# A change to a kernel

A Trainium2 kernel in Tile. Each change is traced through the code before it is run; then its result is given, and at the end why.

## The inputs

From the reference program:

~~~python
kernel_name = 'mk_seq_postln_d2_jaxref_r4_7ae0bc'
~~~

The reference program's inputs, by name, type and shape:

~~~text
L0_attn_x: float32 [2, 1024, 512]
L0_attn_cos: float32 [1024, 32]
L0_attn_sin: float32 [1024, 32]
L0_attn_Wq: float32 [512, 512]
L0_attn_Wk: float32 [512, 512]
L0_attn_Wv: float32 [512, 512]
L0_attn_Wo: float32 [512, 512]
L0_ffn_gate_up_packed: int32 [2816, 64]
L0_ffn_gate_up_scales: float16 [4, 2816]
L0_ffn_down_packed: int32 [512, 176]
L0_ffn_down_scales: float16 [11, 512]
L1_attn_Wq: float32 [32, 512]
L1_attn_Wk: float32 [32, 512]
L1_attn_Wog: float32 [512, 512]
L1_attn_Wig: float32 [512, 512]
L1_attn_Wo: float32 [512, 512]
L1_attn_g_norm_w: float32 [512]
L1_ffn_router_weight: float32 [512]
L1_ffn_router_bias: float32 [1]
L1_ffn_w1: float32 [512, 2048]
L1_ffn_b1: float32 [2048]
L1_ffn_w2: float32 [2048, 512]
L1_ffn_b2: float32 [512]
~~~

## The kernel

This version passes the check below. Lines that stand in the diff are not repeated here, as marked.

~~~python
from contextlib import ExitStack
import numpy as np
import concourse.bass as bass
import concourse.tile as tile
from concourse import mybir
from concourse._compat import with_exitstack
F32 = mybir.dt.float32
F32R = mybir.dt.float32r
F16 = mybir.dt.float16
BF16 = mybir.dt.bfloat16
I32 = mybir.dt.int32
AF = mybir.ActivationFunctionType
ALU = mybir.AluOpType
AX = mybir.AxisListType
PSUM = bass.MemoryType.PSUM
DRAM = bass.MemoryType.DRAM
P = 128
B, T, C = 2, 1024, 512
NB = 4
KC = C // P
I_FF = 1408
NI = I_FF // P
DFF = 2048
NF = DFF // P
TOPK = 512
ROW = C + 4
CH = 64
FG = 2 * NI
CODE = -(1 << 31) + 0x0E000000
UNIT = 2.0**14
def _constants():
    t = np.arange(P)
    tt, ii = t[:, None], t[None, :]
    same = (tt // CH) == (ii // CH)
    mid = (ii // CH) * CH + CH // 2 - 1
    e1 = np.where(same & (tt > mid) & (tt <= ii), 1.0, 0.0)
    e1 -= np.where(same & (tt > ii) & (tt <= mid), 1.0, 0.0)
    e2 = np.where(ii < CH, (tt > ii) & (tt < CH), (tt >= CH) & (tt <= ii)) * 1.0
    e3 = (tt <= ii) * 1.0
    parts = {
        "ident": np.eye(P),
        "cm": -np.concatenate([e1, -e1, e2, e3], axis=1),
        "suf": -1.0 * (tt > ii),
        "caus": same & (tt <= ii),
        "tril": ii < tt,
# ... lines 46 to 54 stand in the diff
        at[name] = (n, a.shape[1])
        n += a.shape[1]
    table = np.concatenate([np.asarray(a, np.float32) for a in parts.values()], axis=1)
    shift = (28 - 4 * (t % 8)).astype(np.int32)[:, None]
    return table, at, shift
_TABLE, _AT, _SHIFT = _constants()
@with_exitstack
def body(ctx: ExitStack, tc: tile.TileContext, a: dict, out: bass.AP):
    nc = tc.nc
    cpool = ctx.enter_context(tc.tile_pool(name="const", bufs=1))
    xpool = ctx.enter_context(tc.tile_pool(name="x", bufs=1))
    xtp = ctx.enter_context(tc.tile_pool(name="xT", bufs=3))
    wpool = ctx.enter_context(tc.tile_pool(name="w", bufs=1))
    sp = ctx.enter_context(tc.tile_pool(name="small", bufs=3))
    pmm = ctx.enter_context(tc.tile_pool(name="pmm", bufs=4, space=PSUM))
    pacc = ctx.enter_context(tc.tile_pool(name="pacc", bufs=4, space=PSUM))
    dram = ctx.enter_context(tc.tile_pool(name="dram", bufs=1, space=DRAM))
    def mm_bank(name):
        return pmm.tile([P, 512], F32, tag="mm", name=name)
    def acc_bank(name):
        return pacc.tile([P, 512], F32, tag="acc", name=name)
    table = cpool.tile([P, _TABLE.shape[1]], F32, name="table")
    nc.scalar.dma_start(out=table, in_=a["table"])
    def const(name):
# ... lines 79 to 86 stand in the diff
        nc.gpsimd.tensor_copy(
            x_row[blk][:, :, C:], const("place")[:, 4 * blk : 4 * blk + 4].unsqueeze(2).to_broadcast([P, 4, ROW - C])
        )
    def load_w(dst, name):
        nc.sync.dma_start(out=dst, in_=a[name].rearrange("(k p) o -> p k o", p=P))
    def load_xT(blk):
        t = xtp.tile([P, KC, 512], F32, tag="xT", name=f"x0T{blk}")
        nc.sync.dma_start(
            out=t, in_=a["xT"][:, blk * 512 : (blk + 1) * 512].rearrange("(k p) t -> p k t", p=P)
        )
        return t
    load_w(Wk, "WkT")
    xT = {0: load_xT(0)}
    load_w(Wv, "WvT")
    xT[1] = load_xT(1)
    load_w(Wq, "WqT")
    load_w(Wo, "WoT")
    for blk in range(NB):
        nc.scalar.dma_start(
            out=x_t[blk], in_=a["x"][blk * 512 : (blk + 1) * 512, :].rearrange("(c p) d -> p c d", p=P)
        )
    shift = cpool.tile([P, 1], I32, name="shift")
    nc.scalar.dma_start(out=shift, in_=a["shift"])
    gw = cpool.tile([P, KC], F32, name="gw")
    nc.scalar.dma_start(out=gw, in_=a["gw"])
    b1 = cpool.tile([P, NF], F32, name="b1")
    nc.scalar.dma_start(out=b1, in_=a["b1"])
    rw = cpool.tile([P, C], F32, name="rw")
    nc.scalar.dma_start(out=rw, in_=a["rw"].to_broadcast([P, C]))
    b2 = cpool.tile([P, C], F32, name="b2")
    nc.scalar.dma_start(out=b2, in_=a["b2"].to_broadcast([P, C]))
    rb = cpool.tile([P, 1], F32, name="rb")
    nc.scalar.dma_start(out=rb, in_=a["rb"].to_broadcast([P, 1]))
# ... lines 120 to 132 stand in the diff
        nc.vector.bn_aggr(mv, st)
    def transposed(x, name):
        pt = mm_bank(name)
        for k in range(KC):
            nc.tensor.transpose(pt[:, k * P : (k + 1) * P], x[:, k * P : (k + 1) * P], ident)
        return pt
    def transpose_block(blk, name):
        t = xtp.tile([P, KC, 512], F32, tag="xT", name=name)
        for i in range(4):
            pt = transposed(x_t[blk][:, i], f"{name}p")
            nc.scalar.copy(t[:, :, i * P : (i + 1) * P], pt.rearrange("p (k t) -> p k t", k=KC))
        return t
    def split_block(blk, name, pool):
        hi = xtp.tile([P, KC, 512], F32R, tag="xT", name=f"{name}h")
        lo = pool.tile([P, KC, 512], F32R, tag="lo", name=f"{name}l")
        for i in range(4):
            pt = transposed(x_t[blk][:, i], f"{name}p").rearrange("p (k t) -> p k t", k=KC)
            cut = slice(i * P, (i + 1) * P)
            nc.scalar.copy(hi[:, :, cut], pt)
            nc.vector.tensor_sub(lo[:, :, cut], pt, hi[:, :, cut].bitcast(F32))
        return hi, lo
    def project(ps, lhs, w, start=True, stop=True):
        for k in range(KC):
            nc.tensor.matmul(ps, lhs[:, k], w[:, k], start=start and k == 0, stop=stop and k == KC - 1)
    fp4 = ctx.enter_context(ExitStack())
    wfp4 = fp4.enter_context(tc.tile_pool(name="wfp4", bufs=1))
    wgu = wfp4.tile([P, KC, 2 * I_FF], F32R, name="wgu")
    wdn = wfp4.tile([P, NI, C], F32, name="wdn")
    gus = wfp4.tile([KC * FG, P], F16, name="gus")
    nc.scalar.dma_start(out=gus, in_=a["gus"].rearrange("k (f p) -> (k f) p", p=P))
    s1 = ctx.enter_context(ExitStack())
    wk = s1.enter_context(tc.tile_pool(name="s1", bufs=2))
    dq = s1.enter_context(tc.tile_pool(name="dq", bufs=2))
    def unpack(dst, packed, scales, n):
        pk = dq.tile([P, 704], I32, tag="pk", name="pk")[:, :n]
        src = bass.AP(packed.tensor, packed.offset, [packed.ap[0], (0, 8), packed.ap[1]])
        nc.sync.dma_start(out=pk, in_=src)
        nc.vector.tensor_scalar(pk, pk, shift, 3, ALU.logical_shift_left, ALU.arith_shift_right)
        nc.vector.tensor_scalar(pk, pk, CODE, None, ALU.bitwise_and)
        half = pk.bitcast(F16).rearrange("p (n two) -> p n two", two=2)[:, :, 1]
        if scales is None:
            nc.gpsimd.tensor_scalar(dst, half, UNIT, None, ALU.mult)
        else:
            sc = dq.tile([P, C], F16, tag="sc", name="sc")[:, :n]
            nc.sync.dma_start(out=sc, in_=scales.to_broadcast([P, n]))
            nc.vector.scalar_tensor_tensor(dst, half, UNIT, sc, ALU.mult, ALU.mult)
    def unpacking():
        n = 704
        for j in range(2 * I_FF // n):
            cut = slice(j * n, (j + 1) * n)
            for g in range(KC):
                yield wgu[:, g, cut], a["gu"][16 * g : 16 * (g + 1), cut], None, n
        for g in range(NI):
            yield wdn[:, g], a["dn"][16 * g : 16 * (g + 1), :], a["dns"][g : g + 1, :], C
    to_unpack = unpacking()
    def unpack_some(n):
        for _ in range(n):
            job = next(to_unpack, None)
            if job is not None:
                unpack(*job)
    def elu1(dst, ps):
        e = wk.tile([P, C], F32, tag="e", name="e")
        nc.vector.tensor_scalar_min(e, ps, 0.0)
        nc.scalar.activation(e, e, AF.Exp)
        nc.vector.scalar_tensor_tensor(dst, ps, 0.0, e, ALU.max, ALU.add)
    for b in range(B):
        kv = [acc_bank(f"kv{b}_{c}") for c in range(KC)]
        pending = None
        def add_kv(i, k, v):
            for c in range(KC):
                nc.tensor.matmul(
                    kv[c][:, : P + 1], k[:, c * P : (c + 1) * P], v[:, c], start=i == 0, stop=i == 7
                )
        for i in range(8):
            lhs = xT[2 * b + i // 4][:, :, (i % 4) * P : (i % 4 + 1) * P]
            kp, vp = mm_bank("kp"), mm_bank("vp")
            project(kp, lhs, Wk)
            project(vp, lhs, Wv)
            if pending is not None:
                add_kv(*pending)
            k = wk.tile([P, C], F32, tag="k", name="k")
            elu1(k, kp)
            v = wk.tile([P, KC, P + 1], F32, tag="v", name="v")
            nc.gpsimd.memset(v[:, :, P : P + 1], 1.0)
            nc.scalar.copy(v[:, :, :P], vp.rearrange("p (c e) -> p c e", c=KC))
            pending = (i, k, v)
            unpack_some(1)
        add_kv(*pending)
        kvm = wk.tile([P, KC, P + 4], F32, tag="kvm", name="kvm", bufs=1)
        heads = const("heads")
        for c in range(KC):
            nc.vector.tensor_mul(kvm[:, c, :P], kv[c][:, :P], heads[:, :P])
            nc.vector.tensor_scalar_mul(kvm[:, c, P:], heads[:, P:], kv[c][:, P : P + 1])
        for j in range(2):
            blk = 2 * b + j
            qT = []
            for c in range(KC):
                qp = mm_bank("qp")
                for k in range(KC):
                    nc.tensor.matmul(
                        qp, Wq[:, k, c * P : (c + 1) * P], xT[blk][:, k], start=k == 0, stop=k == KC - 1
                    )
                q = wk.tile([P, 512], F32, tag="q", name="q", bufs=4)
                elu1(q, qp)
                qT.append(q)
            if blk < 2:
                xT[blk + 2] = load_xT(blk + 2)
            mv = sp.tile([P, 4, 2], F32, tag="mv", name="mv")
            for i in range(4):
                oz = wk.tile([P, KC, 4, 32], F32, tag="oz", name="oz")
                for h in range(2):
                    num = mm_bank("num")[:, : 2 * (P + 4)].rearrange("p (c e) -> p c e", c=2)
                    for c in range(2):
                        nc.tensor.matmul(
                            num[:, c], qT[2 * h + c][:, i * P : (i + 1) * P], kvm[:, 2 * h + c], start=True, stop=True
                        )
                    z = sp.tile([P, 2, 4], F32, tag="z", name="z")
                    nc.vector.tensor_scalar_add(z, num[:, :, P:], 1e-6)
                    nc.vector.reciprocal(z, z)
                    nc.vector.tensor_mul(
                        oz[:, 2 * h : 2 * h + 2],
                        num[:, :, :P].rearrange("p c (h e) -> p c h e", h=4),
                        z.unsqueeze(3).to_broadcast([P, 2, 4, 32]),
                    )
                pt = transposed(oz.rearrange("p c h e -> p (c h e)"), "ozT")
                oT = wk.tile([P, KC, P], F32, tag="oT", name="oT")
                nc.scalar.copy(oT.rearrange("p k t -> p (k t)"), pt)
                ao = acc_bank("ao")
                project(ao, oT, Wo)
                x = x_t[blk][:, i]
                nc.vector.tensor_add(x, ao, x)
                row_stats(mv[:, i], x)
                unpack_some(1)
# ... lines 266 to 273 stand in the diff
        pg = mm_bank("pg")
        nc.tensor.transpose(pg[:, : KC * FG], sg, ident[: KC * FG, : KC * FG])
        scale = wk2.tile([P, KC * FG], F32, name="scale", bufs=1)
        nc.scalar.copy(scale, pg[:, : KC * FG])
        def scaled_sum(f, parts, name):
            acc = wk2.tile([P, 512], F32, tag=name, name=name)
            for k in range(KC):
                ps = mm_bank(f"{name}p")
                for x in parts:
                    nc.tensor.matmul(
                        ps, wgu[:, k, f * P : (f + 1) * P], x[:, k], start=x is parts[0], stop=x is parts[1]
                    )
                s = scale[:, k * FG + f : k * FG + f + 1]
                if k == 0:
                    nc.scalar.activation(acc, ps, AF.Copy, scale=s)
                else:
                    nc.vector.scalar_tensor_tensor(acc, ps, s, acc, ALU.mult, ALU.add)
            return acc
        for blk in range(NB):
            parts = split_block(blk, "x1T", wk2)
            yp = [acc_bank(f"yp{i}") for i in range(4)]
            pending = None
            def add_y(f, h, part):
                for i in part:
                    nc.tensor.matmul(yp[i], h[:, i * P : (i + 1) * P], wdn[:, f], start=f == 0, stop=f == NI - 1)
            for f in range(NI):
                gate = scaled_sum(f, parts, "gate")
                if pending is not None:
                    add_y(*pending, (0, 1))
                up = scaled_sum(NI + f, parts, "up")
                if pending is not None:
                    add_y(*pending, (2, 3))
                g = wk2.tile([P, 512], F32, tag="g", name="g")
                nc.scalar.activation(g, gate, AF.Silu)
                h = wk2.tile([P, 512], F32, tag="h2", name="h", bufs=3)
                nc.vector.tensor_mul(h, up, g)
                pending = (f, h)
            add_y(*pending, range(4))
            ms = sp.tile([P, 4], F32, tag="ms", name="ms")
# ... lines 313 to 320 stand in the diff
                nc.vector.scalar_tensor_tensor(x, yp[i], ms[:, i : i + 1], x, ALU.mult, ALU.add)
                row_stats(mv[:, i], x)
# ... lines 323 to 476 stand in the diff
                )
            nc.vector.tensor_scalar(
                cmp[:, i * P :], row[:, i * P :], col, None, ALU.is_gt, ALU.add, accum_out=cnt[:, i, 1:2]
            )
            nc.vector.scalar_tensor_tensor(
                cmp[:, :P], row[:, i * P : (i + 1) * P], col, const("tril"), ALU.is_equal, ALU.mult,
                accum_out=cnt[:, i, 2:3],
            )
        rank = sp.tile([P, 8], F32, tag="rank", name="rank")
        nc.vector.tensor_reduce(rank, cnt, AX.X, ALU.add)
        nc.vector.tensor_copy(index[b], rank)
        for i in range(8):
            nc.gpsimd.indirect_dma_start(
                out=picked[b][:, :],
                out_offset=bass.IndirectOffsetOnAxis(ap=index[b][:, i : i + 1], axis=0),
                in_=x_row[2 * b + i // 4][:, i % 4],
                in_offset=None,
# ... lines 494 to 516 stand in the diff
        pending = []
        def add_y(i, f, h):
            nc.tensor.matmul(yp[i], h[:, i * P : (i + 1) * P], w2[:, f], start=f == 0, stop=f == NF - 1)
        for f in range(NF):
            hp = mm_bank("hp")
            for k in range(KC):
                nc.tensor.matmul(hp, w1[:, k, f * P : (f + 1) * P], xsT[:, k], start=k == 0, stop=k == KC - 1)
            if len(pending) == 2:
# ... lines 525 to 570 stand in the diff
    def get(name):
        return np.asarray(inputs[name])
    def turned(name):
        return np.ascontiguousarray(get(name).T)
    x = get("L0_attn_x").reshape(B * T, C)
    arrays = {
        "x": np.ascontiguousarray(x),
        "xT": np.ascontiguousarray(x.T),
        "WqT": turned("L0_attn_Wq"),
        "WkT": turned("L0_attn_Wk"),
        "WvT": turned("L0_attn_Wv"),
        "WoT": turned("L0_attn_Wo"),
        "gu": turned("L0_ffn_gate_up_packed"),
        "gus": np.ascontiguousarray(get("L0_ffn_gate_up_scales")),
        "dn": turned("L0_ffn_down_packed"),
        "dns": np.ascontiguousarray(get("L0_ffn_down_scales")),
        "W1qT": turned("L1_attn_Wq"),
        "W1kT": turned("L1_attn_Wk"),
        "WogT": turned("L1_attn_Wog"),
        "WigT": turned("L1_attn_Wig"),
        "W1oT": turned("L1_attn_Wo"),
        "gw": np.ascontiguousarray(get("L1_attn_g_norm_w").reshape(KC, P).T),
        "rw": get("L1_ffn_router_weight").reshape(1, C),
        "rb": get("L1_ffn_router_bias").reshape(1, 1),
        "w1": np.ascontiguousarray(get("L1_ffn_w1")),
        "b1": np.ascontiguousarray(get("L1_ffn_b1").reshape(NF, P).T),
        "w2": np.ascontiguousarray(get("L1_ffn_w2")),
        "b2": get("L1_ffn_b2").reshape(1, C),
        "table": _TABLE,
        "shift": _SHIFT,
    }
    nc = bacc.Bacc("TRN2", target_bir_lowering=False, num_devices=1)
    aps = {
        name: nc.dram_tensor(f"in_{name}", v.shape, mybir.dt.from_np(v.dtype), kind="ExternalInput").ap()
        for name, v in arrays.items()
    }
    out = nc.dram_tensor("out", (B * T, C), F32, kind="ExternalOutput").ap()
    with tile.TileContext(nc) as tc:
        body(tc, aps, out)
    r = run_bass_kernel_spmd(nc, [{f"in_{name}": v for name, v in arrays.items()}], core_ids=[0])
    return r.results[0]["out"].reshape(B, T, C)
~~~

## The check

Each version is built for the chip and then run in the instruction-level simulator with its race detector on. The run must end, and the outputs must be finite and agree with the reference within bounds. A version can fail by a data race, a semaphore race, a deadlock, NaN or inf, wrong values, a read of memory that it has not written, or a refusal by the build. The simulator fills memory that was never written with NaN and refuses most reads of bytes that still belong to an earlier tile. Tile gives a tile its slot at its first write; tiles of one tag take their slots in the order in which the code first writes them, while other ready work may be reordered; a deadlock over slots is found when the kernel is built.

## Change 1, to the kernel above

~~~diff
--- before.py
+++ after.py
@@ -46,9 +46,8 @@
         "heads": np.concatenate([(tt // 32) == (ii // 32), (tt // 32) == np.arange(4)[None, :]], axis=1),
         "one": np.ones((P, 1)),
         "place": tt + P * np.arange(4 * NB)[None, :],
-        "eps5": np.full((P, 1), 1e-5),
-        "eps6": np.full((P, 1), 1e-6),
-        "eps5q": np.full((P, 1), 1e-5 / 4),
+        "mhalf": np.full((P, 4), -0.5),
+        "quads": (tt % 32) == (ii % 32),
     }
     at, n = {}, 0
     for name, a in parts.items():
@@ -79,8 +78,9 @@
         at, n = _AT[name]
         return table[:, at : at + n]
     ident = const("ident")
-    wa0 = wpool.tile([P, 4, KC, C], F32, tag="A", name="wa0")
-    Wq, Wk, Wv, Wo = (wa0[:, i] for i in range(4))
+    def place_w(i, name):
+        return wpool.tile([P, KC, C], F32, tag=f"A{i}", name=name)
+    Wq, Wk, Wv, Wo = (place_w(i, name) for i, name in enumerate(("Wq", "Wk", "Wv", "Wo")))
     x_row = [xpool.tile([P, 4, ROW], F32, tag=f"x{i}", name=f"x{i}") for i in range(NB)]
     x_t = [x[:, :, :C] for x in x_row]
     for blk in range(NB):
@@ -120,13 +120,16 @@
     wqk = cpool.tile([P, KC, 64], F32, name="wqk")
     nc.scalar.dma_start(out=wqk[:, :, 0:32], in_=a["W1qT"].rearrange("(k p) o -> p k o", p=P))
     nc.scalar.dma_start(out=wqk[:, :, 32:64], in_=a["W1kT"].rearrange("(k p) o -> p k o", p=P))
-    def layernorm(x, mv, eps="eps5"):
+    def layernorm(x, mv, eps=1e-5):
         n = x.shape[1]
         rs = sp.tile([P, 4], F32, tag="rs", name="rs")
-        nc.scalar.activation(rs[:, :n], mv[:, :, 1], AF.Sqrt, bias=const(eps))
-        nc.vector.reciprocal(rs[:, :n], rs[:, :n])
+        nc.vector.tensor_scalar_add(rs[:, :n], mv[:, :, 1], eps)
+        nc.gpsimd.tensor_tensor(rs[:, :n], rs[:, :n], const("mhalf")[:, :n], ALU.pow)
         for i in range(n):
             nc.vector.tensor_scalar(x[:, i], x[:, i], mv[:, i, 0:1], rs[:, i : i + 1], ALU.subtract, ALU.mult)
+    def inverse_rms(ms, eps):
+        nc.vector.tensor_scalar(ms, ms, 1.0 / C, eps, ALU.mult, ALU.add)
+        nc.gpsimd.tensor_tensor(ms, ms, const("mhalf"), ALU.pow)
     def row_stats(mv, x):
         st = sp.tile([P, 6], F32, tag="st", name="st")
         nc.vector.bn_stats(st, x)
@@ -266,8 +269,10 @@
             layernorm(x_t[blk], mv)
     unpack_some(1000)
     s1.close()
-    w1 = wpool.tile([P, KC, DFF], F32, tag="A", name="w1")
-    nc.sync.dma_start(out=w1, in_=a["w1"].rearrange("(k p) f -> p k f", p=P))
+    Wog, Wig, W1o = (place_w(i, name) for i, name in enumerate(("Wog", "Wig", "W1o")))
+    load_w(Wig, "WigT")
+    load_w(Wog, "WogT")
+    load_w(W1o, "W1oT")
     with tc.tile_pool(name="s2", bufs=2) as wk2:
         sg = wk2.tile([KC * FG, P], F32, name="sg", bufs=1)
         nc.vector.tensor_copy(sg, gus)
@@ -313,8 +318,7 @@
             for i in range(4):
                 sq = wk2.tile([P, C], F32, tag="sq", name="sq")
                 nc.scalar.activation(sq, yp[i], AF.Square, accum_out=ms[:, i : i + 1])
-            nc.scalar.activation(ms, ms, AF.Sqrt, bias=const("eps6"), scale=1.0 / C)
-            nc.vector.reciprocal(ms, ms)
+            inverse_rms(ms, 1e-6)
             mv = sp.tile([P, 4, 2], F32, tag="mv", name="mv")
             for i in range(4):
                 x = x_t[blk][:, i]
@@ -323,154 +327,175 @@
             layernorm(x_t[blk], mv)
     fp4.close()
     w34 = ctx.enter_context(tc.tile_pool(name="w34", bufs=1))
-    wa1 = w34.tile([P, 3, KC, C], F32, name="wa1")
-    for i, name in enumerate(("WogT", "WigT", "W1oT")):
-        load_w(wa1[:, i], name)
-    Wog, Wig, W1o = (wa1[:, i] for i in range(3))
+    w1 = w34.tile([P, KC, DFF], F32, name="w1")
+    nc.sync.dma_start(out=w1, in_=a["w1"].rearrange("(k p) f -> p k f", p=P))
     w2 = w34.tile([P, NF, C], F32, name="w2")
     nc.sync.dma_start(out=w2, in_=a["w2"].rearrange("(f p) d -> p f d", p=P))
+    wk = ctx.enter_context(tc.tile_pool(name="s34", bufs=1))
     picked = [dram.tile([TOPK, ROW], F32, name=f"picked{b}") for b in range(B)]
     score = [cpool.tile([P, 8], F32, name=f"score{b}") for b in range(B)]
     index = [cpool.tile([P, 8], I32, name=f"index{b}") for b in range(B)]
-    def gla(b, wk):
-        xT = [transpose_block(2 * b + g, "x2T") for g in range(2)]
-        lp = mm_bank("lp")
-        for i in range(8):
+    xT, oT, uT, tri, state, inv = {}, {}, {}, {}, {}, {}
+    def turn(blk):
+        xT[blk] = transpose_block(blk, "x2T")
+    class Gates:
+        def __init__(self, b):
+            lp = mm_bank("lp")
+            for i in range(8):
+                for k in range(KC):
+                    nc.tensor.matmul(
+                        lp[:, i * 64 : (i + 1) * 64],
+                        xT[2 * b + i // 4][:, k, (i % 4) * P : (i % 4 + 1) * P],
+                        wqk[:, k],
+                        start=k == 0,
+                        stop=k == KC - 1,
+                    )
+            lg = lp.rearrange("p (i d) -> p i d", d=64)
+            q, k, l, e = (wk.tile([P, 8, 32], F32, tag=n, name=n) for n in ("q3", "k3", "l3", "e3"))
+            kd = wk.tile([P, 8, 4, 32], F32, tag="kd", name="kd")
+            self.q, self.k, self.l, self.kd = q, k, l, kd
+            nc.scalar.activation(k, lg[:, :, 32:], AF.Exp, scale=-1.0)
+            nc.vector.tensor_scalar_add(k, k, 1.0)
+            nc.vector.reciprocal(k, k)
+            nc.scalar.activation(l, k, AF.Exp)
+            nc.scalar.activation(l, l, AF.Ln, bias=const("one"))
+            red = sp.tile([P, 8], F32, tag="red", name="red")
+            nc.vector.tensor_reduce(red, lg[:, :, :32], AX.X, ALU.max)
+            nc.vector.tensor_sub(q, lg[:, :, :32], red.unsqueeze(2).to_broadcast([P, 8, 32]))
+            nc.scalar.activation(q, q, AF.Exp)
+            den = sp.tile([P, 8], F32, tag="den", name="den")
+            nc.vector.tensor_reduce(den, q, AX.X, ALU.add)
+            nc.vector.reciprocal(den, den)
+            nc.vector.tensor_mul(q, q, den.unsqueeze(2).to_broadcast([P, 8, 32]))
+            ep = mm_bank("ep")
+            nc.tensor.matmul(ep[:, :256], const("suf"), l.rearrange("p i d -> p (i d)"), start=True, stop=True)
+            nc.scalar.activation(e.rearrange("p i d -> p (i d)"), ep[:, :256], AF.Exp)
+            nc.vector.tensor_mul(
+                kd, e.unsqueeze(2).to_broadcast([P, 8, 4, 32]), k.unsqueeze(2).to_broadcast([P, 8, 4, 32])
+            )
+    def scores(blk, gates):
+        part = slice(4 * (blk % 2), 4 * (blk % 2) + 4)
+        def flat(x):
+            return x[:, part].rearrange("p i d -> p (i d)")
+        cp = mm_bank("cp")
+        nc.tensor.matmul(cp, flat(gates.l), const("cm"), start=True, stop=True)
+        ex = wk.tile([P, 512], F32, tag="ex", name="ex")
+        nc.scalar.activation(ex, cp, AF.Exp)
+        tp = mm_bank("tp")
+        nc.tensor.transpose(tp[:, :P], flat(gates.q), ident)
+        nc.tensor.transpose(tp[:, P : 2 * P], flat(gates.k), ident)
+        qp, kp = tp[:, :P], tp[:, P : 2 * P]
+        qm, km, qk = (wk.tile([P, P], F32, tag=n, name=n) for n in ("qm", "km", "qk"))
+        qi = wk.tile([P, 4, P], F32, tag="qi", name="qi")
+        nc.vector.tensor_mul(qm, qp, ex[:, :P])
+        nc.vector.tensor_mul(km, kp, ex[:, P : 2 * P])
+        nc.vector.tensor_mul(qk[:, :CH], kp[:, :CH], ex[:, 256 : 256 + CH])
+        nc.vector.tensor_mul(qk[:, CH:], qp[:, CH:], ex[:, 256 + CH : 384])
+        for i in range(4):
+            own = const("heads")[:, P + i : P + i + 1]
+            nc.vector.scalar_tensor_tensor(qi[:, i], qp, own, ex[:, 384:], ALU.mult, ALU.mult)
+        A = wk.tile([P, 4, P], F32, tag="A3", name="A3")
+        for i in range(4):
+            rows = slice(32 * i, 32 * i + 32)
+            sc = mm_bank("sc")
+            nc.tensor.matmul(sc[:, :P], km[rows], qm[rows], start=True, stop=True)
+            nc.tensor.matmul(sc[:CH, P : P + CH], qk[rows, :CH], qk[rows, CH:], start=True, stop=True)
+            nc.vector.tensor_mul(A[:, i], sc[:, :P], const("caus"))
+            nc.vector.tensor_copy(A[:CH, i, CH:], sc[:CH, P : P + CH])
+        tri[blk] = A, qi
+        own = sp.tile([P, 4], F32, tag="own", name="own")
+        nc.vector.tensor_scalar_mul(own, const("heads")[:, P:], ex[:, 511:512])
+        dp = mm_bank("dp")
+        nc.tensor.matmul(dp[:, :4], const("quads"), own, start=True, stop=True)
+        decay = sp.tile([P, 4], F32, tag="decay", name="decay")
+        nc.vector.tensor_copy(decay, dp[:, :4])
+        for i in range(4):
+            t = 4 * (blk % 2) + i
+            if t == 7:
+                continue
+            up = mm_bank("up3")
+            nc.tensor.matmul(up, gates.kd[:, t].rearrange("p r d -> p (r d)"), x_t[blk][:, i], start=True, stop=True)
+            S = wk.tile([P, C], F32, tag="S", name="S", bufs=4)
+            if t == 0:
+                nc.vector.tensor_copy(S, up)
+            else:
+                nc.vector.scalar_tensor_tensor(S, state[blk // 2, t], decay[:, i : i + 1], up, ALU.mult, ALU.add)
+            state[blk // 2, t + 1] = S
+    def attend(blk):
+        A, qi = tri[blk]
+        o = oT[blk] = wk.tile([P, KC, 512], F32, tag="oT", name="oT")
+        sum2 = wk.tile([P, 512], F32, tag="sum2", name="sum2")
+        for c in range(KC):
+            op = mm_bank("op")
+            cut = slice(c * P, (c + 1) * P)
+            for i in range(4):
+                S = state.get((blk // 2, 4 * (blk % 2) + i))
+                oi = op[:, i * P : (i + 1) * P]
+                nc.tensor.matmul(oi, x_t[blk][:, i, cut], A[:, i], start=True, stop=S is None)
+                if S is not None:
+                    nc.tensor.matmul(oi, S[:, cut], qi[:, i], start=False, stop=True)
+            nc.scalar.copy(o[:, c], op)
+            if c == 0:
+                nc.scalar.activation(sum2, op, AF.Square)
+            else:
+                sq = wk.tile([P, 512], F32, tag="junk", name="sq", bufs=2)
+                nc.scalar.activation(sq, op, AF.Square)
+                nc.gpsimd.tensor_add(sum2, sum2, sq)
+        return sum2
+    def rms(blk, sum2):
+        mp = mm_bank("mp")
+        for i in range(4):
+            nc.tensor.matmul(mp[:, i : i + 1], sum2[:, i * P : (i + 1) * P], const("one"), start=True, stop=True)
+        ms = inv[blk] = sp.tile([P, 4], F32, tag="ms3", name="ms3")
+        nc.vector.tensor_scalar(ms, mp[:, :4], 1.0 / C, 1e-5, ALU.mult, ALU.add)
+        nc.gpsimd.tensor_tensor(ms, ms, const("mhalf"), ALU.pow)
+    banks = {}
+    def gate(blk, m, first=True, last=True):
+        cut = slice(m * P, (m + 1) * P)
+        if first:
+            go = banks[m] = acc_bank("go")
             for k in range(KC):
-                nc.tensor.matmul(
-                    lp[:, i * 64 : (i + 1) * 64],
-                    xT[i // 4][:, k, (i % 4) * P : (i % 4 + 1) * P],
-                    wqk[:, k],
-                    start=k == 0,
-                    stop=k == KC - 1,
-                )
-        lg = lp.rearrange("p (i d) -> p i d", d=64)
-        q = wk.tile([P, 8, 32], F32, tag="q3", name="q3", bufs=1)
-        k = wk.tile([P, 8, 32], F32, tag="k3", name="k3", bufs=1)
-        l = wk.tile([P, 8, 32], F32, tag="l3", name="l3", bufs=1)
-        red = sp.tile([P, 8], F32, tag="red", name="red")
-        nc.vector.tensor_reduce(red, lg[:, :, :32], AX.X, ALU.max)
-        nc.vector.tensor_sub(q, lg[:, :, :32], red.unsqueeze(2).to_broadcast([P, 8, 32]))
-        nc.scalar.activation(k, lg[:, :, 32:], AF.Sigmoid)
-        nc.scalar.activation(q, q, AF.Exp)
-        nc.scalar.activation(l, k, AF.Exp)
-        nc.scalar.activation(l, l, AF.Ln, bias=const("one"))
-        den = sp.tile([P, 8], F32, tag="den", name="den")
-        nc.vector.tensor_reduce(den, q, AX.X, ALU.add)
-        nc.vector.reciprocal(den, den)
-        nc.vector.tensor_mul(q, q, den.unsqueeze(2).to_broadcast([P, 8, 32]))
-        ep = mm_bank("ep")
-        nc.tensor.matmul(ep[:, :256], const("suf"), l.rearrange("p i d -> p (i d)"), start=True, stop=True)
-        ks = wk.tile([P, 8, 32], F32, tag="ks", name="ks", bufs=1)
-        nc.scalar.activation(ks.rearrange("p i d -> p (i d)"), ep[:, :256], AF.Exp)
-        nc.vector.tensor_mul(ks, ks, k)
-        kd = wk.tile([P, 8, 4, 32], F32, tag="kd", name="kd", bufs=1)
-        nc.gpsimd.tensor_copy(kd, ks.unsqueeze(2).to_broadcast([P, 8, 4, 32]))
-        l4 = wk.tile([P, 8, 4, 32], F32, tag="l4", name="l4", bufs=1)
-        nc.gpsimd.tensor_copy(l4, l.unsqueeze(2).to_broadcast([P, 8, 4, 32]))
-        dp = mm_bank("dp")
-        for i in range(8):
-            nc.tensor.matmul(
-                dp[:, i : i + 1], l4[:, i].rearrange("p r d -> p (r d)"), const("one"), start=True, stop=True
+                nc.tensor.matmul(go, Wig[:, k, cut], xT[blk][:, k], start=k == 0, stop=False)
+        if last:
+            go = banks.pop(m)
+            for k in range(KC):
+                nc.tensor.matmul(go, Wog[:, k, cut], oT[blk][:, k], start=False, stop=k == KC - 1)
+            if m == 0:
+                uT[blk] = place_w(3, "uT")
+            sil = wk.tile([P, 512], F32, tag="sil", name="sil", bufs=2)
+            nc.scalar.activation(sil, go, AF.Silu)
+            nc.vector.scalar_tensor_tensor(uT[blk][:, m], oT[blk][:, m], gw[:, m : m + 1], sil, ALU.mult, ALU.mult)
+    def finish(blk):
+        mv = sp.tile([P, 4, 2], F32, tag="mv", name="mv")
+        for i in range(4):
+            ao = acc_bank("ao3")
+            project(ao, uT[blk][:, :, i * P : (i + 1) * P], W1o)
+            x = x_t[blk][:, i]
+            nc.vector.scalar_tensor_tensor(x, ao, inv[blk][:, i : i + 1], x, ALU.mult, ALU.add)
+            row_stats(mv[:, i], x)
+        layernorm(x_t[blk], mv)
+        b, g = blk // 2, blk % 2
+        for i in range(4):
+            junk = wk.tile([P, C], F32, tag="junk", name="junk", bufs=2)
+            nc.vector.scalar_tensor_tensor(
+                junk, x_t[blk][:, i], 1.0, rw, ALU.mult, ALU.mult, accum_out=score[b][:, 4 * g + i : 4 * g + i + 1]
             )
-        decay = sp.tile([P, 8], F32, tag="decay", name="decay")
-        nc.scalar.activation(decay, dp[:, :8], AF.Exp, scale=-1.0)
-        S = None
-        for g in range(2):
-            blk = 2 * b + g
-            part = slice(4 * g, 4 * g + 4)
-            def flat(x):
-                return x[:, part].rearrange("p i d -> p (i d)")
-            cp = mm_bank("cp")
-            nc.tensor.matmul(cp, flat(l), const("cm"), start=True, stop=True)
-            ex = wk.tile([P, 512], F32, tag="ex", name="ex", bufs=1)
-            nc.scalar.activation(ex, cp, AF.Exp)
-            tp = mm_bank("tp")
-            nc.tensor.transpose(tp[:, :P], flat(q), ident)
-            nc.tensor.transpose(tp[:, P : 2 * P], flat(k), ident)
-            qp, kp = tp[:, :P], tp[:, P : 2 * P]
-            qm = wk.tile([P, P], F32, tag="qm", name="qm")
-            km = wk.tile([P, P], F32, tag="km", name="km")
-            qk = wk.tile([P, P], F32, tag="qk", name="qk")
-            qi = wk.tile([P, P], F32, tag="qi", name="qi")
-            nc.vector.tensor_mul(qm, qp, ex[:, :P])
-            nc.vector.tensor_mul(km, kp, ex[:, P : 2 * P])
-            nc.vector.tensor_mul(qk[:, :CH], kp[:, :CH], ex[:, 256 : 256 + CH])
-            nc.vector.tensor_mul(qk[:, CH:], qp[:, CH:], ex[:, 256 + CH : 384])
-            nc.vector.tensor_mul(qi, qp, ex[:, 384:])
-            o = wk.tile([P, 4, C], F32, tag="o", name="o", bufs=1)
-            ms = sp.tile([P, 4], F32, tag="ms", name="ms3")
-            for i in range(4):
-                t = 4 * g + i
-                v = x_t[blk][:, i]
-                rows = slice(32 * i, 32 * i + 32)
-                sc = mm_bank("sc")
-                nc.tensor.matmul(sc[:, :P], km[rows], qm[rows], start=True, stop=True)
-                nc.tensor.matmul(sc[:CH, P : P + CH], qk[rows, :CH], qk[rows, CH:], start=True, stop=True)
-                A = wk.tile([P, P], F32, tag="A3", name="A3")
-                nc.vector.tensor_mul(A, sc[:, :P], const("caus"))
-                nc.vector.tensor_copy(A[:CH, CH:], sc[:CH, P : P + CH])
-                op = acc_bank("op")
-                if S is not None:
-                    nc.tensor.matmul(op, qi[rows], S[rows], start=True, stop=False)
-                nc.tensor.matmul(op, A, v, start=S is None, stop=True)
-                if t < 7:
-                    up = mm_bank("up3")
-                    nc.tensor.matmul(up, kd[:, t].rearrange("p r d -> p (r d)"), v, start=True, stop=True)
-                    Sn = wk.tile([P, C], F32, tag="S", name="S")
-                    if S is None:
-                        nc.vector.tensor_copy(Sn, up)
-                    else:
-                        nc.vector.scalar_tensor_tensor(Sn, S, decay[:, t : t + 1], up, ALU.mult, ALU.add)
-                    S = Sn
-                nc.scalar.copy(o[:, i], op)
-                sq = wk.tile([P, C], F32, tag="sq3", name="sq3")
-                nc.scalar.activation(sq, op, AF.Square, accum_out=ms[:, i : i + 1])
-            nc.scalar.activation(ms, ms, AF.Sqrt, bias=const("eps5"), scale=1.0 / C)
-            nc.vector.reciprocal(ms, ms)
-            mv = sp.tile([P, 4, 2], F32, tag="mv", name="mv")
-            for i in range(4):
-                pt = transposed(o[:, i], "oT3")
-                oT = wk.tile([P, KC, P], F32, tag="oT3", name="oT3")
-                nc.scalar.copy(oT.rearrange("p k t -> p (k t)"), pt)
-                go = acc_bank("go")
-                project(go, xT[g][:, :, i * P : (i + 1) * P], Wig, stop=False)
-                project(go, oT, Wog, start=False)
-                u = wk.tile([P, C], F32, tag="u", name="u")
-                nc.scalar.activation(u, go, AF.Silu)
-                nc.vector.scalar_tensor_tensor(u, o[:, i], ms[:, i : i + 1], u, ALU.mult, ALU.mult)
-                pt = transposed(u, "uT")
-                uT = wk.tile([P, KC, P], F32, tag="uT", name="uT")
-                nc.vector.tensor_mul(
-                    uT, pt.rearrange("p (k t) -> p k t", k=KC), gw.unsqueeze(2).to_broadcast([P, KC, P])
-                )
-                ao = acc_bank("ao3")
-                project(ao, uT, W1o)
-                x = x_t[blk][:, i]
-                nc.vector.tensor_add(x, ao, x)
-                row_stats(mv[:, i], x)
-            layernorm(x_t[blk], mv)
-            for i in range(4):
-                sq = wk.tile([P, C], F32, tag="sq3", name="sq3")
-                nc.vector.scalar_tensor_tensor(
-                    sq, x_t[blk][:, i], 1.0, rw, ALU.mult, ALU.mult,
-                    accum_out=score[b][:, 4 * g + i : 4 * g + i + 1],
-                )
-        nc.vector.tensor_scalar_add(score[b], score[b], rb)
-    def route(b, wk):
+        if g:
+            nc.vector.tensor_scalar_add(score[b], score[b], rb)
+    def route(b):
         s = score[b]
-        row = wk.tile([P, T], F32, tag="row", name="row", bufs=1)
+        row = xtp.tile([P, KC, 512], F32, tag="xT", name="row").rearrange("p k t -> p (k t)")[:, :T]
         for h in range(2):
             rp = mm_bank("rp")
             for i in range(4):
                 col = s[:, 4 * h + i : 4 * h + i + 1]
                 nc.tensor.transpose(rp[:, i * P : (i + 1) * P], col.to_broadcast([P, P]), ident)
             nc.scalar.copy(row[:, h * 512 : (h + 1) * 512], rp)
-        cnt = wk.tile([P, 8, 3], F32, tag="cnt", name="cnt", bufs=1)
+        cnt = sp.tile([P, 8, 3], F32, tag="cnt", name="cnt")
         nc.gpsimd.memset(cnt, 0.0)
         for i in range(8):
             col = s[:, i : i + 1]
-            cmp = wk.tile([P, T], BF16, tag="sq3", name="cmp")
+            cmp = wk.tile([P, T], BF16, tag="junk", name="cmp", bufs=2)
             if i:
                 nc.vector.tensor_scalar(
                     cmp[:, : i * P], row[:, : i * P], col, None, ALU.is_ge, ALU.add, accum_out=cnt[:, i, 0:1]
@@ -494,23 +519,29 @@
                 bounds_check=TOPK - 1,
                 oob_is_err=False,
             )
-    def unpicked(b, wk):
+    def unpicked(b):
         for g in range(2):
             blk = 2 * b + g
             mv = sp.tile([P, 4, 2], F32, tag="mv", name="mv")
             for i in range(4):
                 row_stats(mv[:, i], x_t[blk][:, i])
-            layernorm(x_t[blk], mv, "eps5q")
+            layernorm(x_t[blk], mv, 0.25e-5)
             nc.sync.dma_start(
                 out=out[blk * 512 : (blk + 1) * 512, :].rearrange("(c p) d -> p c d", p=P), in_=x_t[blk]
             )
-    def ffn(b, wk):
-        xs = wk.tile([P, 4, ROW], F32, tag="o", name="xs", bufs=1)
-        nc.sync.dma_start(out=xs, in_=picked[b].rearrange("(c p) d -> p c d", p=P))
+    def fetch(b):
+        xs = wk.tile([P, 4, C], F32, tag="oT", name="xs") if b == 0 else place_w(3, "xs")
+        rows = picked[b].rearrange("(c p) d -> p c d", p=P)
+        nc.sync.dma_start(out=xs, in_=rows[:, :, :C])
+        place = sp.tile([P, 4], F32, tag="placef", name="placef")
+        nc.sync.dma_start(out=place, in_=rows[:, :, C])
         xsT = xtp.tile([P, KC, 512], F32, tag="xT", name="xsT")
         for i in range(4):
             pt = transposed(xs[:, i], "xsTp")
             nc.scalar.copy(xsT[:, :, i * P : (i + 1) * P], pt.rearrange("p (k t) -> p k t", k=KC))
+        return xs, place, xsT
+    def ffn(b, got, beside):
+        xs, placef, xsT = got
         yp = [acc_bank(f"zp{i}") for i in range(4)]
         place = sp.tile([P, 4], I32, tag="place", name="place")
         weight = sp.tile([P, 4], F32, tag="weight", name="weight")
@@ -525,46 +556,66 @@
                 for i in range(4):
                     add_y(i, *pending[0])
                 pending.pop(0)
-            h = wk.tile([P, 512], F32, tag=("u", "uT")[f % 2], name="h4")
+            h = wk.tile([P, 512], F32, tag=("sil", "sil", "h4")[f % 3], name="h4", bufs=(2, 2, 1)[f % 3])
             nc.scalar.activation(h, hp, AF.Gelu_apprx_tanh, bias=b1[:, f : f + 1])
             pending.append((f, h))
+            if f in beside:
+                beside[f]()
             if f == 4:
-                nc.vector.tensor_copy(place, xs[:, :, C])
+                nc.vector.tensor_copy(place, placef)
                 for i in range(4):
-                    sq = wk.tile([P, C], F32, tag="sq3", name="sq3")
+                    junk = wk.tile([P, C], F32, tag="junk", name="junk", bufs=2)
                     nc.vector.scalar_tensor_tensor(
-                        sq, xs[:, i, :C], 1.0, rw, ALU.mult, ALU.mult, accum_out=weight[:, i : i + 1]
+                        junk, xs[:, i], 1.0, rw, ALU.mult, ALU.mult, accum_out=weight[:, i : i + 1]
                     )
                 nc.vector.tensor_scalar(weight, weight, rb, 0.5, ALU.add, ALU.mult)
                 nc.scalar.activation(weight, weight, AF.Tanh)
                 nc.vector.tensor_scalar(weight, weight, 0.25, 0.25, ALU.mult, ALU.add)
                 for i in range(4):
-                    x = xs[:, i, :C]
+                    x = xs[:, i]
                     nc.vector.scalar_tensor_tensor(x, b2, weight[:, i : i + 1], x, ALU.mult, ALU.add)
-            if f == 8:
-                unpicked(b, wk)
         for i in range(4):
             for f, h in pending:
                 add_y(i, f, h)
-            x = xs[:, i, :C]
+            x = xs[:, i]
             nc.vector.scalar_tensor_tensor(x, yp[i], weight[:, i : i + 1], x, ALU.mult, ALU.add)
             mv = sp.tile([P, 1, 2], F32, tag="mv4", name="mv4")
             row_stats(mv[:, 0], x)
-            layernorm(xs[:, i : i + 1, :C], mv, "eps5q")
+            layernorm(xs[:, i : i + 1], mv, 0.25e-5)
             nc.gpsimd.indirect_dma_start(
                 out=out[:, :],
                 out_offset=bass.IndirectOffsetOnAxis(ap=place[:, i : i + 1], axis=0),
-                in_=xs[:, i, :C],
+                in_=xs[:, i],
                 in_offset=None,
                 bounds_check=B * T - 1,
                 oob_is_err=False,
             )
-    with tc.tile_pool(name="s34", bufs=2) as wk:
-        for b in range(B):
-            gla(b, wk)
-            route(b, wk)
-        for b in range(B):
-            ffn(b, wk)
+    turn(0)
+    turn(1)
+    gates = Gates(0)
+    for m in range(KC):
+        gate(0, m, last=False)
+    turn(2)
+    scores(0, gates)
+    for blk in range(NB):
+        sum2 = attend(blk)
+        if blk:
+            finish(blk - 1)
+        if blk == 2:
+            route(0)
+        for m in range(KC):
+            gate(blk, m, first=blk > 0)
+            if m == 0:
+                rms(blk, sum2)
+                if blk == 1:
+                    turn(3)
+                    gates = Gates(1)
+                if blk < 3:
+                    scores(blk + 1, gates)
+    got = fetch(0)
+    finish(3)
+    ffn(0, got, {2: lambda: route(1), 8: lambda: unpicked(0), 12: lambda: unpicked(1)})
+    ffn(1, fetch(1), {})
 def kernel(**inputs):
     import concourse.bacc as bacc
     from concourse.bass_utils import run_bass_kernel_spmd
~~~

### Trace

1. The diff, hunk by hunk.
- Table: three eps columns go; `mhalf` [128,4] and `quads` [128,128] come.
- `wa0` (tag A) becomes four 8 KiB tiles, tags A0 to A3, bufs 1.
- `layernorm` and the new `inverse_rms` use a VectorE add, then GpSimd `ALU.pow`.
- After stage 1, Wog, Wig, W1o take A0, A1, A2; `w1` moves to `w34`.
- Stage 2 calls `inverse_rms`.
- `gla` splits into `turn`, `Gates`, `scores`, `attend`, `rms`, `gate`, `finish`; pool `s34` has bufs 1, S bufs 4, `uT` in A3.
- `route`: `row` joins tag xT, `cnt` moves to `sp`, `cmp` to tag junk.
- `fetch` is new: `xs` in tag oT or A3, `place` by a strided DMA.
- `h` cycles over tags sil, sil, h4.
- A new driver interleaves the blocks and hooks `route(1)` and `unpicked` into `ffn(0)`.

2. Is the `pow` legal? Every operand of `nc.gpsimd.tensor_tensor(ms, ms, const("mhalf"), ALU.pow)` is SBUF; in `rms` the PSUM read `mp[:, :4]` is done by VectorE. Whether GpSimd accepts `pow`, the Trainium skill does not say. This stays an open build risk, not a finding.

3. Tag S, four slots. Write order: `scores(0)` writes S1 to S4 (t=0..3), `scores(1)` S5 to S7 (t=7 skipped), `scores(2)` S1' to S4', `scores(3)` S5' to S7'.
- S5 needs S1's slot. Its readers are the write of S2 and `attend(0)` at i=1. `attend(0)` reads S1 to S3, all earlier in the code. S5 reads S4, a different slot. S6 and S7 take the slots of S2 and S3.
- `attend(1)` reads states 4 to 7: four live, four slots.
- S1' needs S4's slot, freed by `attend(1)`, which precedes `scores(2)`. S2' to S4' follow S5 to S7, freed by the same call.
- `scores(3)` repeats the first case. No cycle.

4. Tag xT, three slots. Order: T0, T1, T2, T3, `row`(0), `xsT`(0), `row`(1), `xsT`(1).
- T3 at blk 1 needs T0: readers `Gates(0)` and the four `gate(0, m, last=False)`, all done.
- `row`(0) at blk 2 needs T1: last reader `gate(1, 3)`, earlier.
- `xsT`(0): T2 and `row`(0) are free after blk 2.
- `row`(1) at f=2: T3 was last read by `gate(3, 3)`.
At most three are live.

5. Tag acc, four banks. The four `go` banks opened with `last=False` fill the pool until `gate(0, m)` closes them. Between them run `turn(2)`, `scores(0)`, `attend(0)`, `rms`, `scores(1)`, which call `mm_bank` only. Each bank holds one group: `start=k == 0` on the Wig half, `start=False` on the Wog half. `finish(0)` first asks for `ao3` at blk 1, after all four Silu reads. The `zp` banks come after `finish(3)`, and the hooks take no acc bank.

6. Single-slot tags. `A3`/`qi` of `scores(blk+1)` wait on `attend(blk)`, earlier. `oT[blk]` waits on `gate(blk-1, 3)`. `uT[blk]` in A3 waits on `finish(blk-1)`, which the driver calls before the gate loop. `Gates(1)` waits on `scores(1)`, traced at blk 0. `xs`(0) in oT waits on `gate(3, 3)`; `xs`(1) in A3 on `finish(3)`. `ms3` has three slots with two live. Every release lies earlier in program order.

7. `h` slots. f=0,1 take sil, f=2 h4, f=3,4 sil, f=5 h4, f=15 sil. At step f, `add_y` consumes `h` of f-2 before `h` of f is made. So f=3 needs f=0's slot, consumed at step 2; f=4 needs f=1's, consumed at step 3; f=5 needs f=2's, consumed at step 4. The `bufs` values match `gate`'s sil at 2.

8. PSUM flags in `attend`. For i=1: `matmul(oi, x_t..., A[:, i], start=True, stop=S is None)`, then `matmul(oi, S[:, cut], qi[:, i], start=False)`. The Trainium skill, PSUM — Partial Sum Buffer, states that a first matmul clears the written-bits of the bank but no data, and that matmuls complete in program order. Each pair finishes before the next `start=True`, so the add finds its bits set. All 512 columns are written before `nc.scalar.copy(o[:, c], op)`.

9. Values of `attend`. `A[:, i]` is [key, query], so the first product is o transposed, [channel, query]. `own` is `heads[:, P+i]`, which zeroes `qi[:, i]` outside rows 32i..32i+31; S holds four replicas through `kd`, so the 128-row contraction equals the old `qi[rows]`, `S[rows]`. `kd` equals old `ks` broadcast. The sigmoid is `1/(1+exp(-x))`; inf needs a logit below about -88 from layernormed rows, not expected.

10. Decay. `ex[:, 511]` is the last column of `-e3`, all ones negated, so row (i,d) holds exp(-sum of l over tile i). `own[p, j]` keeps it where p//32 == j. `quads` then gives `dp[m, j] = ex[32j + m%32, 511]`, indexed by local `decay[:, i]`. For blk 1, i=0, t=4: S5 = S4·decay of tile 4 + up, as before.

11. Gate order. Old: `go` from raw `o`, then `o·ms·silu`, `·gw`, projection. New: the same `go` transposed, `oT[:, m]·gw[:, m]·sil`, and the per-token `inv` applied after the projection, which is linear per row. `sum2` sums squares over c, and the ones matmul sums the partitions. The name order Wog, Wig, W1o matches the `load_w` names.

12. Moved reads of `x_t`. `finish(blk-1)` rewrites `x_t[blk-1]` after `scores(blk-1)`, `attend(blk-1)` and `turn(blk-1)` read it; `turn(3)` precedes `finish(3)`. `score[0]` is full after `finish(1)`, before `route(0)`; `route(1)` follows `finish(3)`. `unpicked(1)` at f=12 rewrites `x_t[2..3]` after `route(1)`'s scatter at f=2, which reads them as `x_row`, the same tiles. Both `unpicked` stores precede the scatters into `out`, the order the old code had per batch. `cnt` keeps its memset.

13. The `place` DMA. `rows[:, :, C]` has row stride 516 elements, so 512 four-byte descriptors. The Trainium skill, DMA: Bandwidth & Descriptors, says a strided last dim lowers to one descriptor per element; 512 is far below 65,535 per engine. Whether the builder refuses such a pattern is not shown. Column C of all 512 rows is written by the scatter, ranks 0..511.

14. Space per partition, last stage, KiB. const: table 1173 columns ≈ 4.6, rw 2, b2 2, wqk 1, about 10. x 32.25, xT 24, w 32, small about 1.5, w34 64. s34: q,k,l,e 4, kd 4, ex 2, qm/km/qk 1.5, qi 2, A3 2, S 8, oT 8, sum2 2, junk 4, sil 4, h4 2 = 43.5. Total about 207.3 against about 208, so bytes: table 4692→4704, shift 32, gw 32, b1 64, rw 2048, b2 2048, rb 32, wqk 1024, score and index 128: const 10112. x 33024, xT 24576, w 32768, w34 65536, s34 44544. small at three bufs: 32-byte tags rs, st, mv, z, ms, red, den, own, decay, ms3, rank, placef, place, weight, mv4 give 15·96 = 1440, cnt 288: 1728. Sum 212288 against about 208 KiB, leaving about 704 bytes. Stages 1 and 2 grow by about 1.1 KiB net; their totals rest partly on omitted lines.

15. Weighing. No slot cycle, race, unwritten read or wrong value follows from the printed lines. The open risks are build refusals: GpSimd `pow`, the strided `place` DMA, and the 704-byte margin. The riskiest new access is `S[:, cut]` accumulated in `attend`, closed by `start=True` immediately before it and `bufs=4`. The version should pass.

Verdict before the run: it passes the check (chance of passing: 62 in 100).

### Result

The version passed the check. It also gave the right result on a Trainium2 chip.

## Why change 1 passed

A near version failed with a data race:

~~~text
PsumBankConflict: PSUM bank conflict (core 0): PE WRITE(op_3729) and the earlier PE WRITE(op_3729) both use PSUM bank 2, partitions 0-31, and nothing orders them: the earlier instruction is PE instruction #1509 and engine PE is only synchronized with PE instructions through #1504. PSUM collision: two Tensor Engine matmuls from different row tiles (stationary operands at SBUF partitions 32 and 64, tiling mode 32x128) write the same PSUM bank quadrant (partitions 0-127 and 0-127) without ordering. The PE array runs different row tiles of one tiling mode concurrently; on trn2 this is NRT error 1004 (PSUM_COLLISION) at 4 or more fp32 columns per matmul and silently wrong sums at 1-2 columns.
[cut]
~~~

From that version to this one:

~~~diff
--- before.py
+++ after.py
@@ -386,10 +386,13 @@
         nc.tensor.transpose(tp[:, P : 2 * P], flat(gates.k), ident)
         qp, kp = tp[:, :P], tp[:, P : 2 * P]
-        qm, km, qk, qi = (wk.tile([P, P], F32, tag=n, name=n) for n in ("qm", "km", "qk", "qi"))
+        qm, km, qk = (wk.tile([P, P], F32, tag=n, name=n) for n in ("qm", "km", "qk"))
+        qi = wk.tile([P, 4, P], F32, tag="qi", name="qi")
         nc.vector.tensor_mul(qm, qp, ex[:, :P])
         nc.vector.tensor_mul(km, kp, ex[:, P : 2 * P])
         nc.vector.tensor_mul(qk[:, :CH], kp[:, :CH], ex[:, 256 : 256 + CH])
         nc.vector.tensor_mul(qk[:, CH:], qp[:, CH:], ex[:, 256 + CH : 384])
-        nc.vector.tensor_mul(qi, qp, ex[:, 384:])
+        for i in range(4):
+            own = const("heads")[:, P + i : P + i + 1]
+            nc.vector.scalar_tensor_tensor(qi[:, i], qp, own, ex[:, 384:], ALU.mult, ALU.mult)
         A = wk.tile([P, 4, P], F32, tag="A3", name="A3")
         for i in range(4):
@@ -428,9 +431,8 @@
             for i in range(4):
                 S = state.get((blk // 2, 4 * (blk % 2) + i))
-                rows = slice(32 * i, 32 * i + 32)
                 oi = op[:, i * P : (i + 1) * P]
                 nc.tensor.matmul(oi, x_t[blk][:, i, cut], A[:, i], start=True, stop=S is None)
                 if S is not None:
-                    nc.tensor.matmul(oi, S[rows, cut], qi[rows], start=False, stop=True)
+                    nc.tensor.matmul(oi, S[:, cut], qi[:, i], start=False, stop=True)
             nc.scalar.copy(o[:, c], op)
             if c == 0:
~~~

The weakest place is `attend`, where four groups, i = 0 to 3, write 128 columns each of one bank, `op = mm_bank("op")`. The near version used `matmul(oi, S[rows, cut], qi[rows], ...)` with `rows = slice(32 * i, 32 * i + 32)`. Each i then put its stationary operand in a different 32-row tile, all writing the same bank. The message names stationary operands at partitions 32 and 64, tiling mode 32x128, likely i = 1 and i = 2.

The Trainium skill, PSUM — Partial Sum Buffer, gives the rule: different row tiles may not write one bank at once, and software must order them. The message agrees. These matmuls write 128 columns, in the range where it gives error 1004; the near version on a chip is not run.

This version keeps one full-array tile: `matmul(oi, S[:, cut], qi[:, i], ...)` contracts over all 128 partitions, and `own = const("heads")[:, P + i : P + i + 1]` zeroes `qi[:, i]` outside rows 32i to 32i+31, so the sum is unchanged.

The earlier kernel had `qi[rows], S[rows]`, and `scores` still has `km[rows], qm[rows]`. Both take a fresh bank inside the loop over i (`acc_bank("op")`, `mm_bank("sc")`).

The trace in hindsight. The trace named the right access without the rule that makes it safe. Steps 8 and 15 closed `S[:, cut]` by the written-bits and `bufs=4`; the 128-row contraction closes it, which step 9 treated as arithmetic. No step checked row tiles against banks, `sc` included.

Step 14 is false in "table 4692→4704": 1173 columns leave out the new `mhalf` (4) and `quads` (128), so the table has 1305 columns, 5220 bytes, padded to 5248. The sum is then 212832, not 212288, and the margin that steps 14 and 15 give as 704 bytes is 160, against a limit that is itself approximate. Its "omitted lines" all stand in the printed kernel, so stages 1 and 2 could have been counted. Step 6 is false in "two live": the driver calls `finish(blk - 1)`, which reads `ms3`, before `rms(blk)` writes the next one, so in code order one is live.

The build and the chip run settle the three doubts: GpSimd `pow`, the strided `place` DMA and the space.

To carry over. When a change gathers several matmuls into one PSUM tile, check the start partition of each stationary operand: 32-row slices at different partitions, of one tiling mode and writing the same bank quadrant, must be kept apart, for example by a PSUM tile each, a masked contraction over all 128 rows, or a wait or an explicit drain between them.
